# A change to a kernel

A Trainium2 kernel in Tile. Each change is traced through the code before it is run; then its result is given, and at the end why.

## The inputs

From the reference program:

~~~python
kernel_name = 'mk_seq_preln_d2_jaxref_r4_1acac3'
~~~

The reference program's inputs, by name, type and shape:

~~~text
L0_attn_x: float32 [4, 2048, 256]
L0_attn_ln1_w: float32 [256]
L0_attn_mu_r: float32 [256]
L0_attn_mu_k: float32 [256]
L0_attn_mu_v: float32 [256]
L0_attn_mu_w: float32 [256]
L0_attn_mu_g: float32 [256]
L0_attn_Wr: float32 [256, 256]
L0_attn_Wk: float32 [256, 256]
L0_attn_Wv: float32 [256, 256]
L0_attn_Wg: float32 [256, 256]
L0_attn_Wo: float32 [256, 256]
L0_attn_w0: float32 [256]
L0_attn_wA: float32 [256, 64]
L0_attn_wB: float32 [64, 256]
L0_attn_u: float32 [16, 16]
L0_attn_gn_w: float32 [16, 16]
L0_attn_gn_b: float32 [16, 16]
L0_attn_ln2_w: float32 [256]
L0_attn_ffn_w1: float32 [256, 1024]
L0_attn_ffn_w2: float32 [1024, 256]
L0_ffn_shared_up: float32 [2, 128, 256]
L0_ffn_shared_down: float32 [2, 256, 128]
L0_ffn_routed_up: float32 [16, 128, 256]
L0_ffn_routed_down: float32 [16, 256, 128]
L0_ffn_router_w: float32 [16, 256]
L1_attn_W_in: float32 [1024, 256]
L1_attn_W_conv: float32 [512, 1, 4]
L1_attn_b_conv: float32 [512]
L1_attn_W_x: float32 [32, 512]
L1_attn_W_dt: float32 [512, 512]
L1_attn_b_dt: float32 [512]
L1_attn_W_out: float32 [256, 512]
L1_attn_A_log: float32 [512, 16]
L1_attn_D: float32 [512]
L1_ffn_router_w0: float32 [256, 32]
L1_ffn_wg0: float32 [32, 256, 128]
L1_ffn_wu0: float32 [32, 256, 128]
L1_ffn_wd0: float32 [32, 128, 256]
L1_ffn_router_w1: float32 [256, 32]
L1_ffn_wg1: float32 [32, 256, 128]
L1_ffn_wu1: float32 [32, 256, 128]
L1_ffn_wd1: float32 [32, 128, 256]
~~~

## The kernel

This version passes the check below. Parts that the changes do not touch are left out, as marked.

~~~python
from contextlib import nullcontext
import numpy as np
import concourse.bacc as bacc
import concourse.bass as bass
import concourse.tile as tile
from concourse import mybir
from concourse._compat import with_exitstack
from concourse.bass_utils import run_bass_kernel_spmd
F32 = mybir.dt.float32
I32 = mybir.dt.int32
AF = mybir.ActivationFunctionType
ALU = mybir.AluOpType
AX = mybir.AxisListType
PSUM = bass.MemoryType.PSUM
DRAM = bass.MemoryType.DRAM
P = 128
D = 256
KC = D // P
TC = 512
S = TC // P
HD = 16
NFF = 1024
E0, K0, SH0 = 16, 4, 2
DI, NS, NCONV = 512, 16, 4
G = DI // P
E1, K1 = 32, 2
EPS_LN = 1e-5
EPS_RMS = 1e-6
C_ID, C_BLK, C_CEN, C_AVG, C_TRI, C_ONE = (i * P for i in range(6))
# ... lines 30 to 38 stand in the diff
M_CONV, M_BC, M_BD, M_D, M_A = 0, 16, 20, 24, 28
M_END = 28 + G * NS
def bcast_dram(ap, n):
    run = 1
    for s in ap.shape:
        run *= s
    return bass.AP(ap.tensor, ap.offset, [[0, n], [1, run]])
class Common:
    def __init__(self, tc, pool, consts):
        self.tc, self.nc = tc, tc.nc
        self.c = pool.tile([P, C_SEL], F32, name="consts_sb")
        self.nc.sync.dma_start(self.c, consts[:, :C_SEL])
        self.eps = pool.tile([P, 3], F32, name="eps_sb")
        for i, v in enumerate((EPS_LN, EPS_RMS, 1.0)):
            self.nc.vector.memset(self.eps[:, i : i + 1], v)
        self.ident = self.c[:, C_ID : C_ID + P]
    def mat(self, col):
        return self.c[:, col : col + P]
    def stats(self, pool, xt):
        nc = self.nc
        st = pool.tile([P, S, 6], F32, name="bn_st")
        mv = pool.tile([P, S, 2], F32, name="bn_mv")
        for s in range(S):
            nc.vector.bn_stats(st[:, s, :], xt[:, s, :])
            nc.vector.bn_aggr(mv[:, s, :], st[:, s, :])
        return mv
    def rsqrt(self, pool, v, which, name):
        r = pool.tile([P, S], F32, name=name)
        self.nc.scalar.activation(r, v, AF.Sqrt, bias=self.eps[:, which : which + 1])
        self.nc.vector.reciprocal(r, r)
        return r
    def normalize(self, out, xt, mv, rstd):
        for s in range(S):
            self.nc.vector.tensor_scalar(
                out[:, s, :], xt[:, s, :], mv[:, s, 0:1], rstd[:, s : s + 1],
                ALU.subtract, ALU.mult,
            )
    def to_features(self, psum, tok, put):
        for kc in range(KC):
            pt = psum.tile([P, TC], F32, tag="mm", name="pt")
            for s in range(S):
                self.nc.tensor.transpose(
# ... lines 81 to 96 stand in the diff
    for n in ("Wr", "Wk", "Wv", "Wg", "Wo"):
        sq[n] = wp.tile([P, KC, D], F32, name=f"a_{n}")
        nc.scalar.dma_start(sq[n], w[n].rearrange("(c p) n -> p c n", p=P))
    lora = w["wA"].shape[1]
    wa = wp.tile([P, KC, lora], F32, name="a_wA")
# ... lines 102 to 281 stand in the diff
        for b in range(nb):
            got = front(b, t)
            if ahead is not None:
                back(*ahead)
            ahead = (b, t, *got)
    back(*ahead)
@with_exitstack
def moe_phase(ctx, tc, cm, nb, nt, x_in, x_out, w, beside=None):
    nc = tc.nc
    ne = SH0 + E0
    wp = ctx.enter_context(tc.tile_pool(name="b_w", bufs=1))
    p2 = ctx.enter_context(tc.tile_pool(name="b_2", bufs=2))
    p3 = ctx.enter_context(tc.tile_pool(name="b_3", bufs=3))
    sm = ctx.enter_context(tc.tile_pool(name="b_s", bufs=3))
    psum = ctx.enter_context(tc.tile_pool(name="b_ps", bufs=4, space=PSUM))
    pacc = ctx.enter_context(tc.tile_pool(name="b_acc", bufs=2, space=PSUM))
    dram = ctx.enter_context(tc.tile_pool(name="b_dr", bufs=3, space=DRAM))
    router = wp.tile([P, KC, E0], F32, name="b_router")
    nc.scalar.dma_start(router, w["router"].rearrange("(c p) e -> p c e", p=P))
    up = wp.tile([P, ne, KC, P], F32, name="b_up")
    nc.scalar.dma_start(up, w["up"].rearrange("e (c p) m -> p e c m", p=P))
    down = wp.tile([P, ne, D], F32, name="b_down")
    nc.scalar.dma_start(down, w["down"].rearrange("e p d -> p e d"))
    def front(b, t):
        if beside is not None:
            beside(b, t)
        xt = p2.tile([P, S, D], F32, name="b_x")
        nc.sync.dma_start(xt, x_in(b, t).rearrange("(s p) d -> p s d", p=P))
        mv = cm.stats(sm, xt)
        rs = cm.rsqrt(sm, mv[:, :, 1], 0, "b_rs")
        xn = p2.tile([P, S, D], F32, name="b_xn")
# ... lines 313 to 315 left out
        pl = psum.tile([P, S, E0], F32, tag="mm", name="p_logit")
# ... lines 317 to 330 left out
        pg = psum.tile([E0, TC], F32, tag="mm", name="p_gate")
# ... lines 332 to 340 left out
        acc = pacc.tile([P, S, D], F32, tag="acc", name="b_acc")
# ... lines 342 to 355 left out
            pu = psum.tile([P, TC], F32, tag="mm", name="p_up")
# ... lines 357 to 395 left out
def mamba_phase(ctx, tc, cm, nb, nt, x_in, x_out, xn_out, logits, w):
    nc = tc.nc
    wp = ctx.enter_context(tc.tile_pool(name="c_w", bufs=1))
    p1 = ctx.enter_context(tc.tile_pool(name="c_1", bufs=1))
    p2 = ctx.enter_context(tc.tile_pool(name="c_2", bufs=2))
    p3 = ctx.enter_context(tc.tile_pool(name="c_3", bufs=3))
    p4 = ctx.enter_context(tc.tile_pool(name="c_4", bufs=4))
    sm = ctx.enter_context(tc.tile_pool(name="c_s", bufs=3))
    psum = ctx.enter_context(tc.tile_pool(name="c_ps", bufs=3, space=PSUM))
    pda = ctx.enter_context(tc.tile_pool(name="c_pda", bufs=4, space=PSUM))
    pacc = ctx.enter_context(tc.tile_pool(name="c_acc", bufs=1, space=PSUM))
    dram = ctx.enter_context(tc.tile_pool(name="c_dr", bufs=3, space=DRAM))
    NM = NS // NC
# ... lines 409 to 428 left out
    few = wp.tile([P, 3], F32, name="c_few")
# ... lines 430 to 439 left out
    state = wp.tile([P, nb, G, NM, NC], F32, name="c_state")
    nc.vector.memset(state, 0.0)
    def col(v, i):
        return vec[:, v + i : v + i + 1]
    def rows(ap):
        return ap.rearrange("(s p) d -> p s d", p=P)
    def moments(mv, name):
        rs = sm.tile([P, S], F32, name=f"{name}_rs")
        nc.gpsimd.tensor_tensor(rs, mv[:, :, 1], few[:, 0:1].to_broadcast([P, S]), ALU.add)
        nc.gpsimd.tensor_tensor(rs, rs, few[:, 1:2].to_broadcast([P, S]), ALU.pow)
        sh = sm.tile([P, S], F32, name=f"{name}_sh")
        nc.gpsimd.tensor_tensor(sh, mv[:, :, 0], few[:, 2:3].to_broadcast([P, S]), ALU.mult)
        nc.gpsimd.tensor_tensor(sh, sh, rs, ALU.mult)
        return rs, sh
    def normal(out, x, s, rs, sh):
        nc.scalar.activation(
            out[:, s, :], x[:, s, :], AF.Identity, bias=sh[:, s : s + 1], scale=rs[:, s : s + 1]
        )
    def transposes(x, kc):
        pt = psum.tile([P, TC], F32, tag="mm", name="pt")
        for s in range(S):
            nc.tensor.transpose(
                pt[:, s * P : (s + 1) * P], x[:, s, kc * P : (kc + 1) * P], cm.ident
            )
        return pt
    def copies(name, src, n, over):
        out = p2.tile([P, n, TC], F32, name=name)
        ap = bass.AP(
            src.tensor, src.offset, [[over[0] * TC, NC], [over[1] * TC, QB], [1, n * TC]]
        )
        nc.sync.dma_start(out.rearrange("p n t -> p (n t)"), ap)
        return out
# ... lines 472 to 480 stand in the diff
        def load():
            c["x"] = p3.tile([P, S, D], F32, name="c_x")
            nc.sync.dma_start(c["x"], rows(x_in(b, t)))
            c["st"] = sm.tile([P, S, 6], F32, name="bn_st")
            c["mv"] = sm.tile([P, S, 2], F32, name="bn_mv")
        def stats(s):
            nc.vector.bn_stats(c["st"][:, s, :], c["x"][:, s, :])
            nc.vector.bn_aggr(c["mv"][:, s, :], c["st"][:, s, :])
        def scale():
            c["rs"], c["sh"] = moments(c["mv"], "c")
        def move():
            c["xn"] = p1.tile([P, S, D], F32, tag="c_n", name="c_xn")
        def turn(kc):
            c["pt"] = transposes(c["xn"], kc)
        def turned(kc):
            if kc == 0:
                c["z"] = p1.tile([P, KC, TC], F32, tag="c_z", name="c_z")
            nc.scalar.copy(c["z"][:, kc, :], c["pt"])
        def project(i):
            pp = psum.tile([P, TC], F32, tag="mm", name="p_in")
            for kc in range(KC):
                nc.tensor.matmul(
                    pp, win[:, kc, i * P : (i + 1) * P], c["z"][:, kc, :],
                    start=(kc == 0), stop=(kc == KC - 1),
                )
            c["pp"] = pp
        def taken(g):
            xc = p2.tile([P, TC + H], F32, name="c_xc")
            nc.scalar.copy(xc[:, 0:H], past[:, b, g, :])
            nc.scalar.copy(xc[:, H : TC + H], c["pp"])
            cv = psum.tile([P, TC], F32, tag="mm", name="p_cv")
# ... lines 512 to 537 left out
            pb = psum.tile([NS, TC], F32, tag="mm", name="p_B")
# ... lines 539 to 552 left out
                c["pd", g] = psum.tile([P, TC], F32, tag="mm", name="p_dt")
# ... lines 554 to 587 left out
        def put(g, k):
            if g == k == 0:
                c["sd"] = dram.tile([G, 2, QB, NC, TC], F32, name="c_sd")
            nc.scalar.dma_start(
                c["sd"][g, k].rearrange("i q t -> q i t"), c[("dt", "dx")[k], g]
            )
# ... lines 594 to 600 left out
        for kc in range(KC):
# ... lines 602 to 628 left out
    def back(n, c):
# ... lines 630 to 635 left out
        def enter(g, m):
            c["u", g, m] = p4.tile([P, NC, TC], F32, name="c_u")
            nc.gpsimd.tensor_tensor(
                c["u", g, m], c["dxr", g],
                c["bb"][:, m : m + 1, :].to_broadcast([P, NC, TC]), ALU.mult,
            )
        def decay(i):
            g, q = i // NS, i % NC
            c["da", i] = pda.tile([P, TC], F32, name="c_da")
            nc.scalar.activation(
                c["da", i], c["dtr", g][:, q, :], AF.Exp, scale=am[:, i : i + 1]
            )
        def scan(i):
            g, m, q = i // NS, i % NS // NC, i % NC
            u = c["u", g, m][:, q, :]
            nc.vector.tensor_tensor_scan(
                u, c["da", i], u, state[:, b, g, m, q : q + 1], ALU.mult, ALU.add
            )
        def keep(g, m):
            nc.scalar.copy(state[:, b, g, m, :], c["u", g, m][:, :, TC - 1])
        def begin(g):
            c["acc"] = pacc.tile([P, TC], F32, name="p_y")
            nc.tensor.matmul(
                c["acc"], dd_w[:, g, :], c["xs"][:, g, :], start=True, stop=False,
                skip_group_check=True,
            )
        def add(g, m):
            for q in range(NC):
                nc.tensor.matmul(
                    c["acc"][q * QB : (q + 1) * QB, :], red, c["u", g, m][:, q, :],
                    start=False, stop=(m == NM - 1), skip_group_check=True,
                )
        def gated(g):
            if g == 0:
                c["y"] = p1.tile([P, G, TC], F32, name="c_y")
            nc.vector.tensor_tensor(c["y"][:, g, :], c["acc"], c["res"][:, g, :], ALU.mult)
        def out_of(h):
            if h == 0:
                c["xo"] = p1.tile([P, S, D], F32, name="c_xo")
            c["po", h] = psum.tile([P, 2, D], F32, tag="mm", name="p_out")
            for s in range(2):
                for g in range(G):
                    k = (2 * h + s) * P
                    nc.tensor.matmul(
                        c["po", h][:, s, :], c["y"][:, g, k : k + P], wout[:, g, :],
                        start=(g == 0), stop=(g == G - 1),
                    )
        def summed(h):
            r = slice(2 * h, 2 * h + 2)
            nc.vector.tensor_tensor(c["xo"][:, r, :], c["po", h], c["x"][:, r, :], ALU.add)
        def store():
            nc.sync.dma_start(rows(x_out(b, t)), c["xo"])
            c["st"] = sm.tile([P, S, 6], F32, name="bn_st")
            c["mv"] = sm.tile([P, S, 2], F32, name="bn_mv")
        def stats(s):
            nc.vector.bn_stats(c["st"][:, s, :], c["xo"][:, s, :])
            nc.vector.bn_aggr(c["mv"][:, s, :], c["st"][:, s, :])
# ... lines 693 to 698 left out
        def turn(kc):
            c["pt"] = transposes(c["wn"], kc)
        def turned(kc):
            if kc == 0:
                c["wt"] = p1.tile([P, KC, TC], F32, tag="c_z", name="c_wt")
            nc.scalar.copy(c["wt"][:, kc, :], c["pt"])
        def logit():
            c["pl"] = psum.tile([P, S, 2 * E1], F32, tag="mm", name="p_logit")
# ... lines 707 to 717 left out
        for g in range(G):
# ... lines 719 to 721 left out
            at(k + 4, begin, g)
            for m in range(NM):
                at(k + NC * m - 8, enter, g, m)
                at(k + NC * m + 5, keep, g, m)
                at(k + NC * m + 5, add, g, m)
            at(k + NS + 3, gated, g)
        for i in range(STEPS):
            at(f + i - 3, decay, i)
            at(f + i, scan, i)
        e = f + STEPS
        for h in range(2):
            at(e + 4 + 4 * h, out_of, h)
            at(e + 8 + 4 * h, summed, h)
        at(e + 13, store)
        for s in range(S):
            at(e + 13 + s, stats, s)
        at(e + 18, scale)
        at(e + 20, move)
        for s in range(S):
            at(e + 21 + s // 2, lambda s=s: normal(c["wn"], c["xo"], s, c["rs"], c["sh"]))
        at(e + 23, store_wn)
        for kc in range(KC):
            at(e + 24 + 3 * kc, turn, kc)
            at(e + 26 + 3 * kc, turned, kc)
        at(e + 30, logit)
        at(e + 34, logit_out)
    for n in range(nb * nt):
# ... lines 749 to 758 stand in the diff
def grouped_phase(ctx, tc, cm, nt, x_in, xn_in, logits, xs, x_out, w):
    nc = tc.nc
    nblk = blocks(nt)
    keep = ctx.enter_context(tc.tile_pool(name="d_k", bufs=1))
    wnp = ctx.enter_context(tc.tile_pool(name="d_wn", bufs=nt // S))
    dram = ctx.enter_context(tc.tile_pool(name="d_dr", bufs=1, space=DRAM))
    wn = []
    for q in range(nt // S):
        wn.append(wnp.tile([P, S, D], F32, name="d_wn"))
        nc.scalar.dma_start(wn[q], xn_in(q).rearrange("(s p) d -> p s d", p=P))
    pos = [keep.tile([P, 2 * nt], I32, name=f"d_pos{k}") for k in range(K1)]
# ... lines 770 to 772 left out
    for g in range(2):
        for i in range(nt):
            for k in range(K1):
                put = nc.gpsimd.indirect_dma_start(
                    out=xs[g][:],
                    out_offset=bass.IndirectOffsetOnAxis(
                        ap=pos[k][:, g * nt + i : g * nt + i + 1], axis=0
# ... lines 780 to 783 left out
                if i + k > 0:
                    tc.declare_no_dep(put.ins, group=f"put{g}", reason="rows are distinct")
                tc.add_to_no_dep_group(f"put{g}", put.ins)
    accp = ctx.enter_context(tc.tile_pool(name="d_a", bufs=1))
    acc = accp.tile([P, nt, D], F32, name="d_acc")
# ... lines 789 to 792 left out
    p2 = ctx.enter_context(tc.tile_pool(name="d_2", bufs=2))
    p3 = ctx.enter_context(tc.tile_pool(name="d_3", bufs=3))
    wp = ctx.enter_context(tc.tile_pool(name="d_w", bufs=2 * S))
    yp = ctx.enter_context(tc.tile_pool(name="d_y", bufs=8))
    psum = ctx.enter_context(tc.tile_pool(name="d_ps", bufs=4, space=PSUM))
    pacc = ctx.enter_context(tc.tile_pool(name="d_acc", bufs=2, space=PSUM))
    ys = [dram.tile([nblk * P, D], F32, name=f"d_ys{g}") for g in range(2)]
    loads = []
    def hidden(g, q):
        xb = p3.tile([P, S, D], F32, name="d_xb")
# ... lines 803 to 816 left out
        xt = p2.tile([P, KC, TC], F32, name="d_xt")
        cm.to_features(psum, xb, lambda kc, pt: nc.vector.tensor_copy(xt[:, kc, :], pt))
        pg, pu = (psum.tile([P, TC], F32, tag="mm", name=f"p_{n}") for n in ("gate", "up"))
# ... lines 820 to 833 left out
        po = pacc.tile([P, S, D], F32, name="p_down")
# ... lines 835 to 878 left out
def route(ctx, tc, cm, nt, nblk, logits, pos, wgt, owner):
# ... lines 880 to 882 left out
    psum = ctx.enter_context(tc.tile_pool(name="r_ps", bufs=4, space=PSUM))
# ... lines 884 to 896 left out
    row = pool.tile([P, n, E1], F32, tag="r_a", name="r_row")
# ... lines 898 to 901 left out
        src = both[:, c : c + m, :].rearrange("p i e -> p (i e)")
# ... lines 903 to 906 left out
        pt = psum.tile([P, m, E1], F32, name="p_tot")
# ... lines 908 to 928 left out
    nb = pool.tile([P, 2 * E1], F32, name="r_nb")
# ... lines 930 to 944 left out
        rows = row[:, g * nt : (g + 1) * nt, :]
# ... lines 946 to 948 left out
    pf = pool.tile([P, n], F32, name="r_pf")
# ... lines 950 to 963 left out
def layers(tc, nb, nt, w, out):
# ... lines 965 to 967 left out
    tiles = n * S
    rows = blocks(tiles) * P
    with (
        tc.tile_pool(name="const", bufs=1) as pool,
        tc.tile_pool(name="between", bufs=1, space=DRAM) as dram,
    ):
        cm = Common(tc, pool, w["consts"])
        zero = pool.tile([P, D], F32, name="zero_sb")
        nc.vector.memset(zero, 0.0)
        def chunks(name):
            made = [dram.tile([TC, D], F32, name=f"{name}_{i}") for i in range(n)]
            return lambda b, t: made[b * nt + t]
        x1, x2, x3, xn = (chunks(name) for name in ("x1", "x2", "x3", "xn"))
        logits = dram.tile([P, tiles, 2 * E1], F32, name="logits_dr")
        xs = [dram.tile([rows, D], F32, name=f"xs{g}_dr") for g in range(2)]
        def clear(b, t):
            part = rows // n
            i = (b * nt + t) * part
            for g in range(2):
                nc.gpsimd.dma_start(
                    xs[g][i : i + part, :].rearrange("(j p) d -> p j d", p=P),
                    zero.unsqueeze(1).to_broadcast([P, part // P, D]),
                )
        def chunk_of(v):
            return lambda b, t: v[b, t * TC : (t + 1) * TC, :]
        y = chunk_of(out)
        rwkv_phase(tc, cm, nb, nt, chunk_of(x), x1, w)
        moe_phase(tc, cm, nb, nt, x1, x2, w, clear)
        mamba_phase(tc, cm, nb, nt, x2, x3, xn, logits, w)
        grouped_phase(
            tc, cm, tiles,
# ... lines 999 to 1017 stand in the diff
    a = {k: np.asarray(v) for k, v in inputs.items()}
    q = {k[len("L0_attn_") :]: v for k, v in a.items() if k.startswith("L0_attn_")}
    m = {k[len("L0_ffn_") :]: v for k, v in a.items() if k.startswith("L0_ffn_")}
    s = {k[len("L1_attn_") :]: v for k, v in a.items() if k.startswith("L1_attn_")}
    f = {k[len("L1_ffn_") :]: v for k, v in a.items() if k.startswith("L1_ffn_")}
    def columns(v):
        return v.reshape(-1, P).T
    def grouped(v):
        return v.reshape(G, P, -1).transpose(1, 0, 2).reshape(P, -1)
    def blocked(v):
        v = v.reshape(G, NC, QB, NC, NS // NC).transpose(3, 2, 0, 4, 1)
# ... lines 1029 to 1037 stand in the diff
    w["down"] = np.concatenate([m["shared_down"], m["routed_down"]]).transpose(0, 2, 1)
    w["mvec"] = np.concatenate(
        [grouped(s["W_conv"])] + [columns(s[n]) for n in ("b_conv", "b_dt", "D")]
        + [blocked(s["A_log"])], axis=1,
    )
    w["b_dt"] = s["b_dt"].reshape(1, DI)
    w["W_in"], w["W_dt"], w["W_out"] = s["W_in"].T, s["W_dt"].T, s["W_out"].T
    w["W_x"] = s["W_x"][NS:].T
    w["router1"] = np.concatenate([f["router_w0"], f["router_w1"]], axis=1)
    for g in range(2):
        wg, wu, wd = (f[f"{n}{g}"] for n in ("wg", "wu", "wd"))
        w[f"experts{g}"] = np.concatenate(
            [wg[:, :P], wg[:, P:], wu[:, :P], wu[:, P:], wd], axis=2
        )
    return {k: np.ascontiguousarray(v) for k, v in w.items()}
def kernel(**inputs):
# ... lines 1054 to 1057 left out
    args = {
# ... lines 1059 to 1064 left out
    with tile.TileContext(nc) as tc:
        layers(tc, shape[0], shape[1] // TC, args, out)
    r = run_bass_kernel_spmd(nc, [arrays], core_ids=[0])
    return r.results[0]["out"]
~~~

## The check

Each version is built for the chip and then run in the instruction-level simulator with its race detector on. The run must end, and the outputs must be finite and agree with the reference within bounds. A version can fail by a data race, a semaphore race, a deadlock, NaN or inf, wrong values, a read of memory that it has not written, or a refusal by the build. The simulator fills memory that was never written with NaN and refuses most reads of bytes that still belong to an earlier tile. Tile gives a tile its slot at its first write; tiles of one tag take their slots in the order in which the code first writes them, while other ready work may be reordered; a deadlock over slots is found when the kernel is built. The race detector takes semaphore waits and drains, with what follows from them, as order. Queue order serves between TensorE's matmuls and transposes, except in the row-tile case below; on another engine it does not order a compute instruction's write after an earlier compute instruction's read, whatever the distance. It also counts as data races, when nothing orders them, two engines on one PSUM bank and 32-partition quadrant, reads included; two matmuls from different row tiles of one tiling mode into one bank and quadrant; and two Pool instructions in which different Q7 cores both read or both write the same 16 partitions, the cores being counted from each operand's start partition. A wait on an engine's compute instruction covers its earlier compute instructions. Most reads of SBUF or PSUM bytes last written under another tensor's name are refused, padding included.

## Change 1, to the kernel above

~~~diff
--- before.py
+++ after.py
@@ -30,9 +30,9 @@
 C_IOTA = 6 * P
 N_IOTA = 160
 C_SEL = C_IOTA + N_IOTA
-C_RED = C_SEL + HD * P
 QB = 32
 NC = P // QB
+C_RED = C_SEL + HD // NC * QB
 C_END = C_RED + QB
 V_LN1, V_MU, V_W0, V_U, V_GNW, V_GNB, V_LN2 = 0, 2, 12, 14, 16, 18, 20
 V_END = 22
@@ -81,16 +81,30 @@
                     pt[:, s * P : (s + 1) * P], tok[:, s, kc * P : (kc + 1) * P], self.ident
                 )
             put(kc, pt)
+class Plan:
+    def __init__(self):
+        self.steps = {}
+    def at(self, step, fn, *args):
+        self.steps.setdefault(step, []).append((fn, args))
+    def run(self, tc):
+        with tc.manual_schedule():
+            for step in sorted(self.steps):
+                for fn, args in self.steps[step]:
+                    fn(*args)
 @with_exitstack
 def rwkv_phase(ctx, tc, cm, nb, nt, x_in, x_out, w):
     nc = tc.nc
     wp = ctx.enter_context(tc.tile_pool(name="a_w", bufs=1))
     p1 = ctx.enter_context(tc.tile_pool(name="a_1", bufs=1))
     p2 = ctx.enter_context(tc.tile_pool(name="a_2", bufs=2))
-    sm = ctx.enter_context(tc.tile_pool(name="a_s", bufs=3))
+    p3 = ctx.enter_context(tc.tile_pool(name="a_3", bufs=3))
+    p4 = ctx.enter_context(tc.tile_pool(name="a_4", bufs=4))
+    sm = ctx.enter_context(tc.tile_pool(name="a_s", bufs=4))
     psum = ctx.enter_context(tc.tile_pool(name="a_ps", bufs=4, space=PSUM))
-    pacc = ctx.enter_context(tc.tile_pool(name="a_acc", bufs=2, space=PSUM))
+    pone = ctx.enter_context(tc.tile_pool(name="a_p1", bufs=1, space=PSUM))
+    pd = ctx.enter_context(tc.tile_pool(name="a_pd", bufs=2, space=PSUM))
     dram = ctx.enter_context(tc.tile_pool(name="a_dr", bufs=3, space=DRAM))
+    NJ = HD // NC
     vec = wp.tile([P, V_END], F32, name="a_vec")
     nc.scalar.dma_start(vec, w["vec"])
     sq = {}
@@ -102,180 +116,375 @@
     nc.scalar.dma_start(wa, w["wA"].rearrange("(c p) n -> p c n", p=P))
     wb = wp.tile([lora, D], F32, name="a_wB")
     nc.scalar.dma_start(wb, w["wB"])
-    sel = wp.tile([P, HD, P], F32, name="a_sel")
-    nc.scalar.dma_start(sel, w["consts"][:, C_SEL:C_RED].rearrange("p (j m) -> p j m", j=HD))
+    sel = wp.tile([P, NJ, QB], F32, name="a_sel")
+    nc.scalar.dma_start(sel, w["consts"][:, C_SEL:C_RED].rearrange("p (j m) -> p j m", j=NJ))
     w1 = wp.tile([P, KC, NFF], F32, name="a_w1")
     nc.scalar.dma_start(w1, w["w1"].rearrange("(c p) n -> p c n", p=P))
     w2 = wp.tile([P, NFF // P, D], F32, name="a_w2")
     nc.scalar.dma_start(w2, w["w2"].rearrange("(c p) n -> p c n", p=P))
+    few = wp.tile([P, 4], F32, name="a_few")
+    for i, v in enumerate((EPS_LN, -0.5, -1.0, EPS_RMS)):
+        nc.vector.memset(few[:, i : i + 1], v)
     last = wp.tile([P, nb, KC], F32, name="a_last")
     nc.vector.memset(last, 0.0)
-    state = wp.tile([P, nb, KC, HD], F32, name="a_state")
+    state = wp.tile([P, nb, KC, NJ, NC], F32, name="a_state")
     nc.vector.memset(state, 0.0)
     def col(v, kc):
         return vec[:, v + kc : v + kc + 1]
-    def project(name, xm, put):
-        for mc in range(KC):
-            pp = psum.tile([P, TC], F32, tag="mm", name=f"p_{name}")
+    def rows(ap):
+        return ap.rearrange("(s p) d -> p s d", p=P)
+    def each(i):
+        return few[:, i : i + 1].to_broadcast([P, S])
+    def small(out, a, b, op):
+        nc.gpsimd.tensor_tensor(out, a, b, op)
+    def transposes(x, kc):
+        pt = psum.tile([P, TC], F32, tag="mm", name="pt")
+        for s in range(S):
+            nc.tensor.transpose(
+                pt[:, s * P : (s + 1) * P], x[:, s, kc * P : (kc + 1) * P], cm.ident
+            )
+        return pt
+    STEPS = KC * HD
+    plan = Plan()
+    at = plan.at
+    def front(n, c):
+        b, t = n % nb, n // nb
+        def load():
+            c["x"] = p1.tile([P, S, D], F32, name="a_x")
+            nc.sync.dma_start(c["x"], rows(x_in(b, t)))
+            c["st"] = sm.tile([P, S, 6], F32, name="bn_st")
+            c["mv"] = sm.tile([P, S, 2], F32, name="bn_mv")
+        def stats(s):
+            nc.vector.bn_stats(c["st"][:, s, :], c["x"][:, s, :])
+            nc.vector.bn_aggr(c["mv"][:, s, :], c["st"][:, s, :])
+        def scales():
+            mean, var = c["mv"][:, :, 0], c["mv"][:, :, 1]
+            rs, r2, sh, s2 = (
+                sm.tile([P, S], F32, name=f"a_{n}") for n in ("rs", "r2", "sh", "s2")
+            )
+            small(rs, var, each(0), ALU.add)
+            small(rs, rs, each(1), ALU.pow)
+            small(r2, rs, rs, ALU.mult)
+            small(r2, r2, var, ALU.mult)
+            small(r2, r2, each(3), ALU.add)
+            small(r2, r2, each(1), ALU.pow)
+            small(r2, r2, rs, ALU.mult)
+            small(sh, mean, each(2), ALU.mult)
+            small(s2, sh, r2, ALU.mult)
+            small(sh, sh, rs, ALU.mult)
+            c["rs"], c["sh"], c["r2"], c["s2"] = rs, sh, r2, s2
+        def normal(s):
+            if s == 0:
+                c["hn"] = p1.tile([P, S, D], F32, tag="a_hn", name="a_hn")
+            nc.scalar.activation(
+                c["hn"][:, s, :], c["x"][:, s, :], AF.Identity,
+                bias=c["s2"][:, s : s + 1], scale=c["r2"][:, s : s + 1],
+            )
+        def turn(kc):
+            c["pt"] = transposes(c["hn"], kc)
+        def turned(kc):
+            if kc == 0:
+                c["h"] = p1.tile([P, KC, TC + 1], F32, name="a_h")
+                nc.scalar.copy(c["h"][:, :, 0], last[:, b, :])
+            nc.scalar.activation(
+                c["h"][:, kc, 1 : TC + 1], c["pt"], AF.Copy, scale=col(V_LN1, kc)
+            )
+            if kc == KC - 1:
+                nc.scalar.copy(last[:, b, :], c["h"][:, :, TC])
+        def differ():
+            c["xx"] = p1.tile([P, KC, TC], F32, name="a_xx")
+            nc.gpsimd.tensor_tensor(
+                c["xx"], c["h"][:, :, 0:TC], c["h"][:, :, 1 : TC + 1], ALU.subtract
+            )
+        def scaled(i, pool, tag):
+            c["m", i] = pool.tile([P, KC, TC], F32, tag=tag, name="a_mix")
+            for kc in range(KC):
+                nc.scalar.activation(
+                    c["m", i][:, kc, :], c["xx"][:, kc, :], AF.Copy, scale=col(V_MU + KC * i, kc)
+                )
+        def mixed(i):
+            nc.gpsimd.tensor_tensor(
+                c["m", i], c["m", i], c["h"][:, :, 1 : TC + 1], ALU.add
+            )
+        def project(name, i, mc, pool=psum, tag="mm"):
+            pp = pool.tile([P, TC], F32, tag=tag, name=f"p_{name}")
             for kc in range(KC):
                 nc.tensor.matmul(
-                    pp, sq[name][:, kc, mc * P : (mc + 1) * P], xm[:, kc, :],
+                    pp, sq[name][:, kc, mc * P : (mc + 1) * P], c["m", i][:, kc, :],
                     start=(kc == 0), stop=(kc == KC - 1),
                 )
-            put(mc, pp)
-    def front(b, t):
-        xt = p2.tile([P, S, D], F32, name="a_x")
-        nc.sync.dma_start(xt, x_in(b, t).rearrange("(s p) d -> p s d", p=P))
-        mv = cm.stats(sm, xt)
-        rs = cm.rsqrt(sm, mv[:, :, 1], 0, "a_rs")
-        ms = sm.tile([P, S], F32, name="a_ms")
-        nc.vector.tensor_tensor(ms, mv[:, :, 1], rs, ALU.mult)
-        nc.vector.tensor_tensor(ms, ms, rs, ALU.mult)
-        r2 = cm.rsqrt(sm, ms, 1, "a_r2")
-        xn = p2.tile([P, S, D], F32, name="a_xn")
-        cm.normalize(xn, xt, mv, rs)
-        hn = p1.tile([P, S, D], F32, name="a_hn")
-        for s in range(S):
-            nc.vector.tensor_scalar_mul(hn[:, s, :], xn[:, s, :], r2[:, s : s + 1])
-        h = p1.tile([P, KC, TC + 1], F32, name="a_h")
-        nc.vector.tensor_copy(h[:, :, 0], last[:, b, :])
-        cm.to_features(
-            psum, hn,
-            lambda kc, pt: nc.scalar.activation(
-                h[:, kc, 1 : TC + 1], pt, AF.Copy, scale=col(V_LN1, kc)
-            ),
-        )
-        nc.vector.tensor_copy(last[:, b, :], h[:, :, TC])
-        xx = p1.tile([P, KC, TC], F32, name="a_xx")
-        nc.vector.tensor_tensor(xx, h[:, :, 0:TC], h[:, :, 1 : TC + 1], ALU.subtract)
-        def mix(i):
-            xm = p2.tile([P, KC, TC], F32, name="a_mix")
-            for kc in range(KC):
-                nc.vector.scalar_tensor_tensor(
-                    xm[:, kc, :], xx[:, kc, :], col(V_MU + KC * i, kc), h[:, kc, 1 : TC + 1],
-                    ALU.mult, ALU.add,
-                )
-            return xm
-        r, k, v, d, g = (p2.tile([P, KC, TC], F32, name=f"a_{n}") for n in "rkvdg")
-        project("Wv", mix(2), lambda mc, pp: nc.scalar.copy(v[:, mc, :], pp))
-        vd = dram.tile([D, TC], F32, name="a_vd")
-        nc.sync.dma_start(vd.rearrange("(c p) t -> p c t", p=P), v)
-        project("Wk", mix(1), lambda mc, pp: nc.scalar.copy(k[:, mc, :], pp))
-        project("Wr", mix(0), lambda mc, pp: nc.scalar.copy(r[:, mc, :], pp))
-        project("Wg", mix(4), lambda mc, pp: nc.scalar.activation(g[:, mc, :], pp, AF.Silu))
-        xw = mix(3)
-        pl = psum.tile([P, TC], F32, tag="mm", name="p_lora")
-        for kc in range(KC):
-            nc.tensor.matmul(
-                pl[:lora, :], wa[:, kc, :], xw[:, kc, :], start=(kc == 0), stop=(kc == KC - 1)
-            )
-        tw = p1.tile([lora, TC], F32, name="a_tw")
-        nc.scalar.activation(tw, pl[:lora, :], AF.Tanh)
-        for mc in range(KC):
-            pw = psum.tile([P, TC], F32, tag="mm", name="p_w")
-            nc.tensor.matmul(pw, wb[:, mc * P : (mc + 1) * P], tw, start=True, stop=True)
-            nc.scalar.activation(d[:, mc, :], pw, AF.Exp, bias=col(V_W0, mc))
-        nc.scalar.activation(d, d, AF.Exp, scale=-1.0)
-        return xt, xn, r, k, v, d, g, vd
-    JB, JS = 8, 4
-    def back(b, t, xt, xn, r, k, v, d, g, vd):
-        acc = pacc.tile([P, KC, TC], F32, tag="acc", name="a_acc")
-        for half in range(KC):
-            for jb in range(HD // JB):
-                vb = p2.tile([P, JB, TC], F32, name="a_vb")
-                for h in range(P // HD):
-                    row = half * P + h * HD + jb * JB
-                    nc.sync.dma_start(
-                        vb[h * HD : (h + 1) * HD, :, :].rearrange("p j t -> p (j t)"),
-                        bcast_dram(vd[row : row + JB, :], HD),
-                    )
-                for js in range(JB // JS):
-                    j0 = jb * JB + js * JS
-                    kv = vb[:, js * JS : (js + 1) * JS, :]
-                    nc.vector.tensor_tensor(
-                        kv, kv, k[:, half : half + 1, :].to_broadcast([P, JS, TC]), ALU.mult
-                    )
-                    sc = p2.tile([P, JS, TC + 1], F32, name="a_sc")
-                    nc.gpsimd.tensor_copy(sc[:, :, 0], state[:, b, half, j0 : j0 + JS])
-                    for j in range(JS):
-                        nc.vector.tensor_tensor_scan(
-                            sc[:, j, 1 : TC + 1], d[:, half, :], kv[:, j, :], sc[:, j, 0:1],
-                            ALU.mult, ALU.add,
-                        )
-                    nc.gpsimd.tensor_copy(state[:, b, half, j0 : j0 + JS], sc[:, :, TC])
-                    nc.vector.tensor_tensor(
-                        kv, sc[:, :, 0:TC], r[:, half : half + 1, :].to_broadcast([P, JS, TC]),
-                        ALU.mult,
-                    )
-                    for j in range(JS):
-                        nc.tensor.matmul(
-                            acc[:, half, :], sel[:, j0 + j, :], kv[:, j, :],
-                            start=(j0 + j == 0), stop=(j0 + j == HD - 1),
-                        )
-        o = p1.tile([P, KC, TC], F32, name="a_o")
-        for half in range(KC):
-            ruk = p2.tile([P, TC], F32, name="a_ruk")
-            nc.vector.scalar_tensor_tensor(
-                ruk, r[:, half, :], col(V_U, half), k[:, half, :], ALU.mult, ALU.mult
-            )
-            pb = psum.tile([P, TC], F32, tag="mm", name="p_bonus")
-            nc.tensor.matmul(pb, cm.mat(C_BLK), ruk, start=True, stop=True)
-            nc.vector.tensor_tensor(ruk, pb, v[:, half, :], ALU.mult)
-            oh = o[:, half, :]
-            nc.vector.tensor_tensor(oh, acc[:, half, :], ruk, ALU.add)
-            pc = psum.tile([P, TC], F32, tag="mm", name="p_cen")
-            nc.tensor.matmul(pc, cm.mat(C_CEN), oh, start=True, stop=True)
-            s2 = p2.tile([P, TC], F32, name="a_s2")
-            nc.scalar.activation(s2, pc, AF.Square)
-            pv = psum.tile([P, TC], F32, tag="mm", name="p_var")
-            nc.tensor.matmul(pv, cm.mat(C_AVG), s2, start=True, stop=True)
-            nc.scalar.activation(s2, pv, AF.Sqrt, bias=cm.eps[:, 0:1])
-            nc.vector.reciprocal(s2, s2)
-            nc.vector.tensor_tensor(oh, pc, s2, ALU.mult)
-            nc.vector.tensor_scalar(oh, oh, col(V_GNW, half), col(V_GNB, half), ALU.mult, ALU.add)
-            nc.vector.tensor_tensor(oh, oh, g[:, half, :], ALU.mult)
-        po = pacc.tile([P, S, D], F32, tag="acc", name="a_po")
-        for s in range(S):
+            c["p", name, mc] = pp
+        def take(name, mc, func):
+            if mc == 0:
+                c[name] = p2.tile([P, KC, TC], F32, name=f"a_{name}")
+            nc.scalar.activation(c[name][:, mc, :], c["p", f"W{name}", mc], func)
+        def v_out(mc):
+            if mc == 0:
+                c["vd"] = dram.tile([D, TC], F32, name="a_vd")
+            rows_of = bass.AP(
+                c["vd"].tensor, c["vd"][mc * P : (mc + 1) * P, :].offset,
+                [[TC, NC], [NC * TC, QB], [1, TC]],
+            )
+            nc.scalar.dma_start(rows_of, c["v"][:, mc, :])
+        def lora_in():
+            pl = psum.tile([P, TC], F32, tag="mm", name="p_lora")
             for kc in range(KC):
                 nc.tensor.matmul(
-                    po[:, s, :], o[:, kc, s * P : (s + 1) * P], sq["Wo"][:, kc, :],
+                    pl[:lora, :], wa[:, kc, :], c["m", 3][:, kc, :],
                     start=(kc == 0), stop=(kc == KC - 1),
                 )
-        x1 = p1.tile([P, S, D], F32, name="a_x1")
-        nc.vector.tensor_tensor(x1, po, xn, ALU.add)
-        mv = cm.stats(sm, x1)
-        ms = sm.tile([P, S], F32, name="a_ms")
-        nc.vector.tensor_tensor(ms, mv[:, :, 0], mv[:, :, 0], ALU.mult)
-        nc.vector.tensor_tensor(ms, ms, mv[:, :, 1], ALU.add)
-        rs = cm.rsqrt(sm, ms, 1, "a_rs")
-        h2n = p1.tile([P, S, D], F32, name="a_h2n")
-        for s in range(S):
-            nc.vector.tensor_scalar_mul(h2n[:, s, :], x1[:, s, :], rs[:, s : s + 1])
-        h2 = p1.tile([P, KC, TC], F32, name="a_h2")
-        cm.to_features(
-            psum, h2n,
-            lambda kc, pt: nc.scalar.activation(h2[:, kc, :], pt, AF.Copy, scale=col(V_LN2, kc)),
-        )
-        nc.gpsimd.tensor_tensor(x1, x1, xt, ALU.add)
-        a = p1.tile([P, NFF // P, TC], F32, name="a_act")
-        for fc in range(NFF // P):
+            c["pl"] = pl
+        def lora_act():
+            c["tw"] = p1.tile([lora, TC], F32, name="a_tw")
+            nc.scalar.activation(c["tw"], c["pl"][:lora, :], AF.Tanh)
+        def decay(half):
+            c["d", half] = pd.tile([P, TC], F32, name="a_d")
+            nc.tensor.matmul(
+                c["d", half], wb[:, half * P : (half + 1) * P], c["tw"], start=True, stop=True
+            )
+        def decayed(half, i):
+            if i == 0:
+                nc.scalar.activation(c["d", half], c["d", half], AF.Exp, bias=col(V_W0, half))
+            else:
+                nc.scalar.activation(c["d", half], c["d", half], AF.Exp, scale=-1.0)
+        f = n * STEPS
+        at(f - 60, load)
+        for s in range(S):
+            at(f - 50 + s // 2, stats, s)
+        at(f - 48, scales)
+        for s in range(S):
+            at(f - 41 + s // 2, normal, s)
+        for kc in range(KC):
+            at(f - 37 + kc, turn, kc)
+            at(f - 36 + kc, turned, kc)
+        at(f - 34, differ)
+        pools = {2: (p2, "a_m"), 1: (p2, "a_m"), 3: (p2, "a_m"), 0: (p2, "a_mr"), 4: (p1, "a_mg")}
+        for k, i in enumerate((2, 1, 3, 0, 4)):
+            at(f - 32 + 2 * k, scaled, i, *pools[i])
+            at(f - 31 + 2 * k, mixed, i)
+        for mc in range(KC):
+            at(f - 30 + mc, project, "Wv", 2, mc)
+            at(f - 29 + mc, take, "v", mc, AF.Copy)
+            at(f - 28 + mc, v_out, mc)
+            at(f - 28 + mc, project, "Wk", 1, mc)
+            at(f - 27 + mc, take, "k", mc, AF.Copy)
+            at(f - 4 + mc, project, "Wg", 4, mc)
+            at(f - 3 + mc, take, "g", mc, AF.Silu)
+        at(f - 24, lora_in)
+        at(f - 22, lora_act)
+        for half in range(KC):
+            k = f - 15 + 17 * half
+            at(k, decay, half)
+            at(k + 1, decayed, half, 0)
+            at(k + 2, decayed, half, 1)
+            at(f + 2 + 16 * half, project, "Wr", 0, half, pone, "a_r")
+    def back(n, c):
+        b, t = n % nb, n // nb
+        def v_in(half, js):
+            vb = p4.tile([P, NC, TC], F32, name="a_vb")
+            src = c["vd"][half * P + js * NC, :]
+            ap = bass.AP(
+                c["vd"].tensor, src.offset, [[HD * TC, P // HD], [0, HD], [1, NC * TC]]
+            )
+            nc.sync.dma_start(vb.rearrange("p n t -> p (n t)"), ap)
+            c["vb", half, js] = vb
+        def enter(half, js):
+            vb = c["vb", half, js]
+            nc.gpsimd.tensor_tensor(
+                vb, vb, c["k"][:, half : half + 1, :].to_broadcast([P, NC, TC]), ALU.mult
+            )
+        def begin(half, js):
+            c["sc", half, js] = p3.tile([P, NC, TC + 1], F32, name="a_sc")
+            nc.scalar.copy(c["sc", half, js][:, :, 0], state[:, b, half, js, :])
+        def scan(half, js, j):
+            sc = c["sc", half, js]
+            nc.vector.tensor_tensor_scan(
+                sc[:, j, 1 : TC + 1], c["d", half], c["vb", half, js][:, j, :], sc[:, j, 0:1],
+                ALU.mult, ALU.add,
+            )
+        def read(half, js):
+            sc = c["sc", half, js]
+            r = c["p", "Wr", half]
+            nc.vector.tensor_tensor(
+                sc[:, :, 0:TC], sc[:, :, 0:TC],
+                r.unsqueeze(1).to_broadcast([P, NC, TC]), ALU.mult,
+            )
+            nc.scalar.copy(state[:, b, half, js, :], sc[:, :, TC])
+        def add(half, js):
+            if js == 0:
+                c["acc"] = pone.tile([P, TC], F32, tag="a_acc", name="a_acc")
+            for q in range(NC):
+                nc.tensor.matmul(
+                    c["acc"][q * QB : (q + 1) * QB, :], sel[:, js, :],
+                    c["sc", half, js][:, q, 0:TC],
+                    start=(js == 0), stop=(js == NJ - 1),
+                )
+        def bonus(half):
+            c["ruk", half] = p2.tile([P, TC], F32, name="a_ruk")
+            nc.vector.scalar_tensor_tensor(
+                c["ruk", half], c["p", "Wr", half], col(V_U, half), c["k"][:, half, :],
+                ALU.mult, ALU.mult,
+            )
+        def bonus_sum(half):
+            c["pb"] = psum.tile([P, TC], F32, tag="mm", name="p_bonus")
+            nc.tensor.matmul(c["pb"], cm.mat(C_BLK), c["ruk", half], start=True, stop=True)
+        def bonus_v(half):
+            nc.vector.tensor_tensor(c["ruk", half], c["pb"], c["v"][:, half, :], ALU.mult)
+        def summed(half):
+            if half == 0:
+                c["o"] = p2.tile([P, KC, TC], F32, name="a_o")
+            nc.vector.tensor_tensor(c["o"][:, half, :], c["acc"], c["ruk", half], ALU.add)
+        def centre(half):
+            c["pc"] = psum.tile([P, TC], F32, tag="mm", name="p_cen")
+            nc.tensor.matmul(c["pc"], cm.mat(C_CEN), c["o"][:, half, :], start=True, stop=True)
+        def square(half):
+            c["s2", half] = p2.tile([P, TC], F32, name="a_s2")
+            nc.scalar.activation(c["s2", half], c["pc"], AF.Square)
+            nc.scalar.copy(c["o"][:, half, :], c["pc"])
+        def vary(half):
+            c["pv"] = psum.tile([P, TC], F32, tag="mm", name="p_var")
+            nc.tensor.matmul(c["pv"], cm.mat(C_AVG), c["s2", half], start=True, stop=True)
+        def spread(half):
+            nc.scalar.activation(c["s2", half], c["pv"], AF.Ln, bias=cm.eps[:, 0:1])
+            nc.scalar.activation(c["s2", half], c["s2", half], AF.Exp, scale=-0.5)
+        def divide(half):
+            oh = c["o"][:, half, :]
+            nc.gpsimd.tensor_tensor(oh, oh, c["s2", half], ALU.mult)
+        def affine(half):
+            oh = c["o"][:, half, :]
+            nc.scalar.activation(
+                oh, oh, AF.Identity, bias=col(V_GNB, half), scale=col(V_GNW, half)
+            )
+        def gated(half):
+            oh = c["o"][:, half, :]
+            nc.gpsimd.tensor_tensor(oh, oh, c["g"][:, half, :], ALU.mult)
+        def reload():
+            c["xb"] = p2.tile([P, S, D], F32, tag="a_xb", name="a_x")
+            nc.sync.dma_start(c["xb"], rows(x_in(b, t)))
+        def renormal(s):
+            if s == 0:
+                c["xn"] = p1.tile([P, S, D], F32, name="a_xn")
+            nc.scalar.activation(
+                c["xn"][:, s, :], c["xb"][:, s, :], AF.Identity,
+                bias=c["sh"][:, s : s + 1], scale=c["rs"][:, s : s + 1],
+            )
+        def out_of(h):
+            if h == 0:
+                c["x1"] = p1.tile([P, S, D], F32, name="a_x1")
+            c["po", h] = psum.tile([P, 2, D], F32, tag="mm", name="a_po")
+            for s in range(2):
+                k = (2 * h + s) * P
+                for kc in range(KC):
+                    nc.tensor.matmul(
+                        c["po", h][:, s, :], c["o"][:, kc, k : k + P], sq["Wo"][:, kc, :],
+                        start=(kc == 0), stop=(kc == KC - 1),
+                    )
+        def joined(h):
+            r = slice(2 * h, 2 * h + 2)
+            nc.vector.tensor_tensor(c["x1"][:, r, :], c["po", h], c["xn"][:, r, :], ALU.add)
+            if h == 0:
+                c["st"] = sm.tile([P, S, 6], F32, name="bn_st")
+                c["mv"] = sm.tile([P, S, 2], F32, name="bn_mv")
+        def stats(s):
+            nc.vector.bn_stats(c["st"][:, s, :], c["x1"][:, s, :])
+            nc.vector.bn_aggr(c["mv"][:, s, :], c["st"][:, s, :])
+        def scales():
+            mean, var = c["mv"][:, :, 0], c["mv"][:, :, 1]
+            c["r3"] = sm.tile([P, S], F32, name="a_r3")
+            small(c["r3"], mean, mean, ALU.mult)
+            small(c["r3"], c["r3"], var, ALU.add)
+            small(c["r3"], c["r3"], each(3), ALU.add)
+            small(c["r3"], c["r3"], each(1), ALU.pow)
+        def normal(s):
+            if s == 0:
+                c["h2n"] = p1.tile([P, S, D], F32, tag="a_hn", name="a_h2n")
+            nc.scalar.activation(
+                c["h2n"][:, s, :], c["x1"][:, s, :], AF.Copy, scale=c["r3"][:, s : s + 1]
+            )
+        def residual():
+            nc.gpsimd.tensor_tensor(c["xb"], c["x1"], c["xb"], ALU.add)
+        def turn(kc):
+            c["pt"] = transposes(c["h2n"], kc)
+        def turned(kc):
+            if kc == 0:
+                c["h2"] = p1.tile([P, KC, TC], F32, name="a_h2")
+            nc.scalar.activation(c["h2"][:, kc, :], c["pt"], AF.Copy, scale=col(V_LN2, kc))
+        def wide(fc):
             pf = psum.tile([P, TC], F32, tag="mm", name="p_f1")
             for kc in range(KC):
                 nc.tensor.matmul(
-                    pf, w1[:, kc, fc * P : (fc + 1) * P], h2[:, kc, :],
+                    pf, w1[:, kc, fc * P : (fc + 1) * P], c["h2"][:, kc, :],
                     start=(kc == 0), stop=(kc == KC - 1),
                 )
-            nc.scalar.activation(a[:, fc, :], pf, AF.Gelu)
-        pf = pacc.tile([P, S, D], F32, tag="acc", name="a_pf")
-        for s in range(S):
-            for fc in range(NFF // P):
+            c["pf", fc] = pf
+        def gelu(fc):
+            if fc == 0:
+                c["a"] = p1.tile([P, NFF // P, TC], F32, name="a_act")
+            nc.scalar.activation(c["a"][:, fc, :], c["pf", fc], AF.Gelu)
+        def narrow(s, k):
+            if k == 0:
+                c["pf2", s] = psum.tile([P, D], F32, tag="mm", name="a_pf")
+            n_fc = NFF // P
+            for fc in range(k * n_fc // 2, (k + 1) * n_fc // 2):
                 nc.tensor.matmul(
-                    pf[:, s, :], a[:, fc, s * P : (s + 1) * P], w2[:, fc, :],
-                    start=(fc == 0), stop=(fc == NFF // P - 1),
-                )
-        nc.vector.tensor_tensor(x1, pf, x1, ALU.add)
-        nc.sync.dma_start(x_out(b, t).rearrange("(s p) d -> p s d", p=P), x1)
-    pipeline(nb, nt, front, back)
+                    c["pf2", s], c["a"][:, fc, s * P : (s + 1) * P], w2[:, fc, :],
+                    start=(fc == 0), stop=(fc == n_fc - 1),
+                )
+        def total(s):
+            nc.vector.tensor_tensor(c["xb"][:, s, :], c["pf2", s], c["xb"][:, s, :], ALU.add)
+        def store():
+            nc.sync.dma_start(rows(x_out(b, t)), c["xb"])
+        f = n * STEPS
+        for half in range(KC):
+            for js in range(NJ):
+                k = f + HD * half + NC * js
+                at(k - 12, v_in, half, js)
+                at(k - 6, enter, half, js)
+                at(k - 2, begin, half, js)
+                for j in range(NC):
+                    at(k + j, scan, half, js, j)
+                at(k + 5, read, half, js)
+                at(k + 7, add, half, js)
+            k = f + HD * half
+            at(k + 8, bonus, half)
+            at(k + 11, bonus_sum, half)
+            at(k + 13, bonus_v, half)
+            at(k + 20, summed, half)
+            at(k + 21, centre, half)
+            at(k + 22, square, half)
+            at(k + 23, vary, half)
+            at(k + 25, spread, half)
+            at(k + 26, divide, half)
+            at(k + 28, affine, half)
+            at(k + 29, gated, half)
+        at(f + 34, reload)
+        for s in range(S):
+            at(f + 52 + s // 2, renormal, s)
+        for h in range(2):
+            at(f + 56 + h, out_of, h)
+            at(f + 58 + h, joined, h)
+        for s in range(S):
+            at(f + 60 + s // 2, stats, s)
+        at(f + 62, scales)
+        at(f + 64, residual)
+        for s in range(S):
+            at(f + 66 + s // 2, normal, s)
+        for kc in range(KC):
+            at(f + 70 + kc, turn, kc)
+            at(f + 71 + kc, turned, kc)
+        for fc in range(NFF // P):
+            at(f + 73 + fc, wide, fc)
+            at(f + 74 + fc, gelu, fc)
+        for s in range(S):
+            for k in range(2):
+                at(f + 81 + 2 * s + k, narrow, s, k)
+            at(f + 84 + 2 * s, total, s)
+        at(f + 91, store)
+    for n in range(nb * nt):
+        c = {}
+        front(n, c)
+        back(n, c)
+    plan.run(tc)
 def pipeline(nb, nt, front, back):
     ahead = None
     for t in range(nt):
@@ -472,9 +681,8 @@
     STEPS = G * NS
     AHEAD = STEPS + 16
     H = NCONV - 1
-    plan = {}
-    def at(step, fn, *args):
-        plan.setdefault(step, []).append((fn, args))
+    plan = Plan()
+    at = plan.at
     def front(n, c):
         b, t = n % nb, n // nb
         f = n * STEPS - AHEAD
@@ -749,10 +957,7 @@
         c = {}
         front(n, c)
         back(n, c)
-    with tc.manual_schedule():
-        for step in sorted(plan):
-            for fn, args in plan[step]:
-                fn(*args)
+    plan.run(tc)
 def blocks(nt):
     return K1 * nt + E1
 @with_exitstack
@@ -999,19 +1204,32 @@
             lambda q: x3(q // nt, q % nt), lambda q: xn(q // nt, q % nt), logits, xs,
             lambda q: y(q // nt, q % nt), w,
         )
+def output_order():
+    v = np.arange(P).reshape(P // HD, HD // NC, NC)
+    return v.transpose(2, 0, 1).reshape(-1)
 def constants():
     p = np.arange(P)
-    same = (p[:, None] // HD == p[None, :] // HD).astype(np.float32)
     eye = np.eye(P, dtype=np.float32)
+    order = output_order()
+    head = order // HD
     parts = [None] * 9
     parts[C_ID // P] = eye
-    parts[C_BLK // P] = same
+    parts[C_BLK // P] = (p[:, None] // HD == head[None, :]).astype(np.float32)
+    same = (head[:, None] == head[None, :]).astype(np.float32)
     parts[C_CEN // P] = eye - same / HD
     parts[C_AVG // P] = same / HD
     parts[C_TRI // P] = (p[:, None] < p[None, :]).astype(np.float32)
     parts[C_ONE // P] = np.ones((P, P), np.float32)
     parts[6] = np.tile(np.arange(N_IOTA, dtype=np.float32), (P, 1))
-    parts[7] = np.concatenate([same * (p[None, :] % HD == j) for j in range(HD)], axis=1)
+    m = np.arange(QB)
+    nj = HD // NC
+    parts[7] = np.concatenate(
+        [
+            ((p[:, None] // HD == m[None, :] // nj) & (m[None, :] % nj == j)).astype(np.float32)
+            for j in range(nj)
+        ],
+        axis=1,
+    )
     parts[8] = (p[:, None] % QB == np.arange(QB)[None, :]).astype(np.float32)
     return np.ascontiguousarray(np.concatenate(parts, axis=1), dtype=np.float32)
 def host_layouts(inputs):
@@ -1029,9 +1247,13 @@
         return v.reshape(P, G * NS)
     vecs = ("ln1_w", "mu_r", "mu_k", "mu_v", "mu_w", "mu_g", "w0", "u", "gn_w", "gn_b", "ln2_w")
     w = {"x": q["x"], "consts": constants()}
+    perm = np.concatenate([half * P + output_order() for half in range(KC)])
+    for n in ("gn_w", "gn_b"):
+        q[n] = q[n].reshape(-1)[perm]
     w["vec"] = np.concatenate([columns(q[n]) for n in vecs], axis=1)
-    for n in ("Wr", "Wk", "Wv", "Wg", "Wo", "wA", "wB"):
+    for n in ("Wr", "Wk", "wA", "wB"):
         w[n] = q[n]
+    w["Wv"], w["Wg"], w["Wo"] = q["Wv"][:, perm], q["Wg"][:, perm], q["Wo"][perm]
     w["w1"], w["w2"] = q["ffn_w1"], q["ffn_w2"]
     w["router"] = m["router_w"].T
     w["up"] = np.concatenate([m["shared_up"], m["routed_up"]]).transpose(0, 2, 1)
~~~

### Trace

1. The hunks in order.
 - Constants: `C_RED = C_SEL + HD // NC * QB`, with `QB` and `NC` moved above it.
 - New `Plan` class. The pools `p3`, `p4`, `pone` and `pd` appear, `sm` goes to 4, and the old `pacc` goes.
 - `sel` becomes `[P, NJ, QB]`, `state` becomes `[P, nb, KC, NJ, NC]`, and `few` is added.
 - The rwkv `front` and `back` become step plans with tags `a_m`, `a_mr`, `a_mg`, `a_hn`, `a_xb`, `a_r`, `a_acc`, `mm`.
 - mamba uses `Plan`.
 - `constants` and `host_layouts` get an output order for Wv, Wg, Wo, gn_w, gn_b.

2. Constants. NC=4, so C_RED = C_SEL+128. `parts[7]` has 4 blocks of 32 columns, 128 in all; the widths agree. `parts[8]` starts at C_RED as before.

3. Does the output order hold? `order[q*32+h*4+js] = h*16+js*4+q`. In `v_out`, partition q*32+i goes to row q+4i. With i=h*4+js that is h*16+4js+q, so `a_vd` gets natural rows. `v_in` reads from row half*128+js*4 with dims `[[16*TC, 8],[0,16],[1,4*TC]]`: partition h*16+i gets rows h*16+js*4..+3. The last row is 128+112+12+3=255, inside. k, d and r stay natural. `add` puts q into partitions 32q.., and `sel[p,js,m]` is one for p//16==m//4 and m%4==js, so row 32q+4h+js holds column 4js+q of head h. That is `order`. BLK maps natural rows to ordered heads, and CEN and AVG use ordered heads on both sides. Wo rows and the gn vectors are permuted alike. The values agree.

4. PSUM banks: `mm` 4, `a_r` 1, `a_acc` 1, `a_d` 2, which is 8 of 8, and each tile is at most 2 KiB.

5. SBUF bytes per partition, with lora 64 and nb 4 from the inputs' shapes.
 - const: 3712+32+1024 = 4768.
 - `a_w`: 96+10240+512+1024+512+8192+8192+32+32+512 = 29344.
 - `a_1`: seven tiles of 4096, plus 4128, 2048, 16384 = 51232.
 - `a_2`: 2 x 32768 = 65536.
 - `a_3`: 3 x 8224 = 24672.
 - `a_4`: 4 x 8192 = 32768.
 - `a_s`: 4 x 288 = 1152.

 The sum is 209472 against about 208 KiB, the usable size the Trainium skill's SBUF page gives. It fits with about 3,400 to spare; a larger lora or nb adds only hundreds of bytes.

6. Does any `mm` tile need a slot whose holder is read later in the plan? The period is 32. Modulo 32, write to last read: Wv 2-3, 3-4; Wk 4-5, 5-6; pc1 5-6; back pt 6-7, 7-8; pv1 7-9; lora 8-10; f1 from 9-10 to 16-17; pb0 11-13; a_pf 17-20, 19-22, 21-24, 23-26; pc0 21-22; pv0 23-25; po 24-26, 25-27; pb1 27-29; front pt 27-28, 28-29; Wg 28-29, 29-30. The densest place is step 25: pv0, po0, po1 and the last a_pf, four live. At step 24 po0 needs the third a_pf gone; `total` is chunk n-2's, inserted before chunk n-1's `out_of`. At step 29 Wg1 may need pb1, whose `bonus_v` is chunk n's and precedes n+1's project. In strict rotation the fourth tile back is always finished.

7. Single-slot PSUM. `a_r` half 0 is written at f+2 and last read by `read(0,3)` at f+12+5=f+17; half 1 is written at f+18, last read f+33; the next chunk writes at f+34. `a_acc`: f+7 to `summed` at f+20, next f+23; half 1 ends f+36, next f+39. `a_d`, two slots: half 0 scans end at f+15 and the next half 0 is written at f+17; half 1 ends at f+31, next f+34. All references point backwards.

8. SBUF slots. `a_vb`: loaded at k-12, last scan k+3, fourth tile later at k+4; one step to spare. `a_sc`: k-2 to k+7, third later k+10. `a_m`: tile 3 at f-28 takes the slot of mix 2, last read f-29. `a_mr`: f-26 to f+18, second later f+38. `a_mg`: f-24 to f-3, next f+8. `a_hn`: residues 23-28 for `hn`, 2-7 for `h2n`. `a_xb`: f+34 to store f+91, second later f+98. `a_v` ends f+29, second later f+35; `a_g` f+45 against f+61. `a_rs` and `a_sh`: f-48 to f+53, fourth later f+80. `a_x`: last read f-40, next load f-28. `a_act`: f+74 to f+88, next f+106. `a_vd`, in DRAM: f-28 to f+16. No cycle over slots.

9. Is anything read before it is written? `h[:, :, 0]` comes from `last`, which is memset. `state` is memset. `begin` writes `sc` column 0 before scan j=0; columns 1..TC come from the scans at k..k+3, and `read` follows at k+5. `narrow(0,0)` at f+81 uses fc 0..3, and `gelu(7)` is also at f+81; `narrow(0,1)` is at f+82. `acc` quadrants are fully written at js=0. The dict keys `"s2"` and `("s2", half)` differ, so `renormal` and `normal` get their own scalars.

10. The accumulation groups. Four quadrants of one bank are open together with `start=(js == 0)` each. By the Trainium skill's PSUM page, `first_mm` clears bits only in the quadrants written, and groups in different quadrants are independent. All use K=128, hence one row tile; the column tiles differ. `skip_group_check` is absent here, unlike in mamba, where one group starts on 128 partitions and continues on 32; here start and stop cover the same rows. The group checker itself is unseen.

11. Operands. Pool touches `vb`, `k`, `xx`, `h`, `m`, `o`, `s2`, `g`, `x1`, `xb` and small tiles, all SBUF from partition 0. Vector instructions have one PSUM tensor each: `scan` d, `read` r, `bonus` r, `bonus_v` pb, `summed` acc, `joined` po, `total` pf2. ACT writes fp32 in place to `a_d`.

12. Same-engine write after read: `last` is read by ACT at f-36 and written at f-35; that write reads `h` from the ACT activation just before it, so its wait covers the earlier read. `state` is read at `begin` and written after `sc`, which comes through Vector scans that wait on `begin`. `o` is rewritten by ACT from `pc`, whose matmul read `o`; the wait on `pc` covers it.

13. Arithmetic: r2 = rs(var·rs²+eps)^-0.5, s2 = -mean·r2, sh = -mean·rs; `xn`, `hn` and both residuals match the old formulas. Ln then Exp with -0.5 gives the old rsqrt.

14. Forecast: no fault found. The riskiest new accesses are the four open groups in `a_acc`, closed by the per-quadrant start and stop, and the `a_vb` slot, closed by k+4 > k+3. The SBUF margin and the group check keep some doubt; a pass is expected.

Verdict before the run: it passes the check (chance of passing: 80 in 100).

### Result

The version passed the check. It also gave the right result on a Trainium2 chip.

## Why change 1 passed

A near version deadlocked:

~~~text
DeadlockException: Deadlock detected!
Tile a_vb_383 (needed by I-384, InstDMACopy from kernel.py::288) is waiting for a slot of tag 'a_vb' (without tag= or offset=, a tile's tag is its name) of pool 'a_4' (bufs=4); all of that tag's slots are held by a_vb_316, a_vb_325, a_vb_342, a_vb_359.
Tile a_mix_385 (needed by I-386, InstActivation from kernel.py::201) is waiting for a slot of tag 'a_mr' of pool 'a_1' (bufs=1); all of that tag's slots are held by a_mix_262.
If the tiles on a line above must be live at the same time, raise bufs= for their tag or give some of them another tag.
  line 1286, in kernel: with tile.TileContext(nc) as tc:
~~~

From that version to this one (the hunks that bear on the fault; 7 others are left out):

~~~diff
--- before.py
+++ after.py
@@ -248,28 +249,28 @@
                 nc.scalar.activation(c["d", half], c["d", half], AF.Exp, scale=-1.0)
         f = n * STEPS
-        at(f - 62, load)
-        for s in range(S):
-            at(f - 54 + s // 2, stats, s)
-        at(f - 52, scales)
-        for s in range(S):
-            at(f - 46 + s // 2, normal, s)
+        at(f - 60, load)
+        for s in range(S):
+            at(f - 50 + s // 2, stats, s)
+        at(f - 48, scales)
+        for s in range(S):
+            at(f - 41 + s // 2, normal, s)
         for kc in range(KC):
-            at(f - 43 + kc, turn, kc)
-            at(f - 42 + kc, turned, kc)
-        at(f - 39, differ)
-        pools = {2: (p2, "a_m"), 1: (p2, "a_m"), 3: (p2, "a_m"), 0: (p1, "a_mr"), 4: (p1, "a_mg")}
+            at(f - 37 + kc, turn, kc)
+            at(f - 36 + kc, turned, kc)
+        at(f - 34, differ)
+        pools = {2: (p2, "a_m"), 1: (p2, "a_m"), 3: (p2, "a_m"), 0: (p2, "a_mr"), 4: (p1, "a_mg")}
         for k, i in enumerate((2, 1, 3, 0, 4)):
-            at(f - 37 + 2 * k, scaled, i, *pools[i])
-            at(f - 36 + 2 * k, mixed, i)
+            at(f - 32 + 2 * k, scaled, i, *pools[i])
+            at(f - 31 + 2 * k, mixed, i)
         for mc in range(KC):
-            at(f - 33 + mc, project, "Wv", 2, mc)
-            at(f - 32 + mc, take, "v", mc, AF.Copy)
-            at(f - 31 + mc, v_out, mc)
-            at(f - 29 + mc, project, "Wk", 1, mc)
-            at(f - 28 + mc, take, "k", mc, AF.Copy)
-            at(f - 5 + mc, project, "Wg", 4, mc)
+            at(f - 30 + mc, project, "Wv", 2, mc)
+            at(f - 29 + mc, take, "v", mc, AF.Copy)
+            at(f - 28 + mc, v_out, mc)
+            at(f - 28 + mc, project, "Wk", 1, mc)
+            at(f - 27 + mc, take, "k", mc, AF.Copy)
+            at(f - 4 + mc, project, "Wg", 4, mc)
             at(f - 3 + mc, take, "g", mc, AF.Silu)
-        at(f - 25, lora_in)
-        at(f - 23, lora_act)
+        at(f - 24, lora_in)
+        at(f - 22, lora_act)
         for half in range(KC):
             k = f - 15 + 17 * half
@@ -306,5 +307,5 @@
             r = c["p", "Wr", half]
             nc.vector.tensor_tensor(
-                c["vb", half, js], sc[:, :, 0:TC],
+                sc[:, :, 0:TC], sc[:, :, 0:TC],
                 r.unsqueeze(1).to_broadcast([P, NC, TC]), ALU.mult,
             )
@@ -316,5 +317,5 @@
                 nc.tensor.matmul(
                     c["acc"][q * QB : (q + 1) * QB, :], sel[:, js, :],
-                    c["vb", half, js][:, q, :],
+                    c["sc", half, js][:, q, 0:TC],
                     start=(js == 0), stop=(js == NJ - 1),
                 )
@@ -437,5 +439,5 @@
             for js in range(NJ):
                 k = f + HD * half + NC * js
-                at(k - 15, v_in, half, js)
+                at(k - 12, v_in, half, js)
                 at(k - 6, enter, half, js)
                 at(k - 2, begin, half, js)
~~~

The tile on which the near version broke is the mix-0 tile, which feeds `project, "Wr", 0, half, pone, "a_r"` at f+2 and f+18. It is first written at f-26. One slot would ask the next chunk to write it at f+6, before the f+18 read. The entry `0: (p2, "a_mr")` gives two slots, so reuse comes at f+38.

The near version had `0: (p1, "a_mr")` and wrote at f-31, so chunk 1's `scaled` came at f+1. That is the message's second line: I-386 waits for `a_mix_262`. ACT is in order, so `begin(0, 1)` at f+2 sits behind I-386. Vector stops at its first scan, f+4. The f+18 projection needs `a_r` released by reads that never run, so `a_mix_262` stays held.

The `a_vb` line likely follows from this. There `read` wrote into `vb` and `add` read it at k+7, while the fourth load later was issued at k-15+16 = k+1. `read(0, 0)` at f+5 stood behind the blocked f+4 scan, so `a_vb_316` was never freed. The `a_vb` wait without the `a_mr` one was not run. Now `read` stays in `sc`, the last `vb` read is at k+3 and the reload at k+4.

The deciding rule, slots assigned at first write in code order, comes from the check's text and the message.

The trace in hindsight. The forecast was right. Step 8 decided it: `a_mr` from f-26 to f+18 with the second tile later at f+38, and `a_vb` last scanned at k+3 with its slot taken again at k+4. Recounted, the single-slot PSUM intervals of step 7, the `mm` residues of step 6 and the byte sum of 209472 all hold. Step 10 left the group check unseen; the passed run settles it for this kernel. The four quadrant groups in `a_acc` also gave right values on the chip.

To carry over. When a hand-ordered plan overlaps chunks, compare each tile's last read with the step at which the tile `bufs` places later is first written; if that write comes first, check whether the in-order engine that waits there also carries work that the release needs.
